# A change to a kernel

A Trainium2 kernel in raw Bass. Each change is traced through the code before it is run; then its result is given, and at the end why.

## The inputs

The reference program's inputs, by name, type and shape:

~~~text
L0_attn_x: float32 [8, 256, 256]
L0_attn_qkv_w: float32 [768, 256]
L0_attn_qkv_norm_w: float32 [256]
L0_attn_proj_w: float32 [256, 256]
L0_attn_proj_norm_w: float32 [256]
L0_attn_norm_w: float32 [256]
L0_attn_s: float32 [16]
L0_ffn_gate_w: float32 [256, 64]
L0_ffn_bias: float32 [64]
L0_ffn_w_gate: float32 [64, 256, 96]
L0_ffn_w_up: float32 [64, 256, 96]
L0_ffn_w_down: float32 [64, 96, 256]
L0_ffn_ws_gate: float32 [256, 96]
L0_ffn_ws_up: float32 [256, 96]
L0_ffn_ws_down: float32 [96, 256]
L0_c: float32 [8, 256]
L0_wmod: float32 [256, 1536]
~~~

## The kernel

This version passes the check below. Parts that the changes do not touch are left out, as marked.

~~~python
from contextlib import ExitStack
import concourse.bass as bass
from concourse import mybir
ALU = mybir.AluOpType
ACT = mybir.ActivationFunctionType
F32 = mybir.dt.float32
BF16 = mybir.dt.bfloat16
U32 = mybir.dt.uint32
AX_X = mybir.AxisListType.X
RADD = bass.bass_isa.ReduceOp.add
P = 128
B, N, C = 8, 256, 256
HEADS, HD = 16, 16
T = 128
NT = N // T
KC = C // P
HPJ = HEADS // KC
E, TOPK, F = 64, 6, 96
# ... lines 19 to 27 left out
PAIRS = E // 2
# ... lines 29 to 51 left out
def seen(eng, sem, count):
    if isinstance(count, int) and count <= 0:
        return
    eng.wait_ge(sem, count)
def adaln_attention_moe(nc, x, qkv_w, qkv_norm_w, proj_w, proj_norm_w, norm_w, s, gate_w, bias,
                        w_gate, w_up, w_down, ws_gate, ws_up, ws_down, c, wmod, out):
    with ExitStack() as ctx:
        def sb(name, shape, dt=F32):
            return ctx.enter_context(nc.sbuf_tensor(name, shape, dt))
        def sem(name):
            return ctx.enter_context(nc.semaphore(name))
# ... lines 63 to 65 left out
        ident = sb("ident", [P, P])
# ... lines 67 to 90 left out
        gate_sb = sb("gate_sb", [P, KC, E])
# ... lines 92 to 123 left out
        oT = sb("oT", [P, NT, KC, T])
        osq = sb("osq", [P, NT, KC, T])
# ... lines 126 to 128 left out
        x2 = [sb(f"x2_{i}", [P, NT, C]) for i in range(2)]
        bn2 = sb("bn2", [P, NT, 6])
        mv2 = sb("mv2", [P, NT, 2])
        ve2 = sb("ve2", [P, NT])
        rstd2 = sb("rstd2", [P, NT])
        z2 = sb("z2", [P, NT, C])
        h2row = [sb(f"h2row{i}", [P, NT, KEYS]) for i in range(HBUF)]
        h2T = sb("h2T", [P, KC, N])
        r_exp = sb("r_exp", [P, NT, E])
# ... lines 138 to 160 left out
        picks = sb("picks", [P, 2 * PAIRS])
        pick_u = sb("pick_u", [P, PAIRS], U32)
        pick_t = sb("pick_t", [P, PAIRS], U32)
        pick_j = sb("pick_j", [P, PAIRS], U32)
        tile_f = sb("tile_f", [P, PAIRS])
        j_f = sb("j_f", [P, PAIRS])
        tok_f = sb("tok_f", [P, PAIRS])
# ... lines 168 to 174 left out
        unramp = neg_gap
# ... lines 176 to 198 left out
        abs_rows, sign_rows = sh_g[0:B], z2[0:B]
        y_in = [flat[:, NT * TOPK * C * i:NT * TOPK * C * (i + 1)].rearrange("p (i j c) -> p i j c", i=NT, j=TOPK)
                for i in range(YBUF)]
        ygb = [z1, z2]
        ps_s = ctx.enter_context(nc.psum_tensor("ps_s", [P, 4, 512], F32))
        ps_o = ctx.enter_context(nc.psum_tensor("ps_o", [P, 512], F32))
        ps_a = ctx.enter_context(nc.psum_tensor("ps_a", [P, 512], F32))
        ps_b = ctx.enter_context(nc.psum_tensor("ps_b", [P, 512], F32))
        ps_c = ctx.enter_context(nc.psum_tensor("ps_c", [P, 512], F32))
        e_xt = [ps_a[:, 0:C], ps_b[:, 0:C]]
        e_gups = [ps_s[:, i, 0:2 * F] for i in range(NBUF)]
        e_hts = [ps_s[0:F, NBUF + i, 0:P] for i in range(NBUF)]
# ... lines 211 to 219 stand in the diff
        q_all q_tp q_step q_w p_mean p_step m_exp m_ct m_mm m_cols m_rows0 m_rows ln1_ve ln1_rstd
        z1_ready xt_done
        hT_ready hsq_ready q_done q_taken k_done k_taken v_done
        v_taken kt_done rr_a rr2_ready eps_ready klam_ready qlam_ready kv_done state_ready sc
        mk pv o_taken os_done f5 f_ready proj_done attn_ready x2_ready ln2_ve ln2_rstd
        z2_ready h2_mul h2_ready h2t_done h2T_ready lg_done lg_exp r1 selbf_ready w_step w_ready
        carry_ready gu_done sg_exp sg1 sh_ready dn_done sh_gated pre_ready pos_done slots_ready hot_ready ramp_ready inv_done picks_added
        unramped ix_ready xtp
# ... lines 228 to 230 left out
        S = {n: sem(n) for n in names}
# ... lines 232 to 246 left out
        def before(v, start):
            return isinstance(v, int) and v < start
        def at_end(v, end):
            return isinstance(v, int) and v >= end
        @block.sync
        def _(sp):
# ... lines 253 to 264 left out
            sp.dma_start(gate_sb[:], gate_w.rearrange("(k p) e -> p k e", p=P)).then_inc(S["ld_shared"], 16)
# ... lines 266 to 303 left out
            for n in range(OBUF // 2):
                sp.wait_ge(S[f"st_put{n}"], 32 * ((PAIRS // 2 - 1 - n) // (OBUF // 2) + 1))
# ... lines 306 to 315 left out
        def _(pool):
# ... lines 317 to 335 left out
            hb = head_block[:].rearrange("p (g e) -> p g e", e=HD)
# ... lines 337 to 368 left out
            def norm2_rows(b):
                pool.wait_ge(S["z2_ready"], b + 1)
# ... lines 371 to 373 left out
                g.tensor_tensor(rows, z2[:], spread(mod_b[b % 2][:, 2], 1, NT), ALU.mult).then_inc(S["h2_mul"], 1)
                pool.wait_ge(S["h2_mul"], b + 1)
                g.tensor_tensor(rows, rows, spread(mod_b[b % 2][:, 1], 1, NT), ALU.add).then_inc(S["h2_ready"], 1)
            def unramp_table():
                g.memset(unramp[:], 0.0).then_inc(S["c_const"], 1)
# ... lines 379 to 382 left out
            def step(s):
# ... lines 384 to 389 left out
                g.tensor_tensor(q_lam[:], qT[:, :, T:2 * T], lam_q[:], ALU.mult).then_inc(S["qlam_ready"], 1)
# ... lines 391 to 406 left out
            def get(q):
                seen(pool, S["xtp"], q + 1 - XBUF)
                seen(pool, S["wcol_ready"], q + 1 - XBUF)
                g.indirect_dma_start(out=xr[q % XBUF], out_offset=None, in_=h2_dram,
                                     in_offset=bass.IndirectOffsetOnAxis(ap=tok_ix[:, q:q + 1], axis=0),
                                     bounds_check=last_row, oob_is_err=False).then_inc(S[f"ld_xr{q % XBUF}"], 16)
# ... lines 413 to 426 left out
        def _(act):
            a = nc.scalar
            a.dma_start(qkv_raw, qkv_w.rearrange("(a p) c -> p a c", p=P)).then_inc(S["ld_qkvw"], 16)
            def copy(out_, in_, scale=1.0):
                return a.activation(out_, in_, ACT.Copy, scale=scale)
# ... lines 432 to 443 left out
            a.activation(lam_rev[:], s_row[:], ACT.Exp, scale=neg_left[:, 0:1]).then_inc(S["c_lam"], 1)
            def norm1_out(b):
                act.wait_ge(S["xt_done"], b + 1)
                seen(act, S["inv_done"], b - 3)
                seen(act, S["v_done"], b)
                seen(act, S["kt_done"], b)
                for j in range(KC):
                    last = a.activation(hT[:, j], ps_a[:, N * j:N * j + N], ACT.Identity,
                                        scale=mod_cols[:, 2 + j, b:b + 1], bias=mod_cols[:, j, b:b + 1])
                last.then_inc(S["hT_ready"], 1)
                act.wait_ge(S["hT_ready"], b + 1)
                a.activation(hsq, hT, ACT.Square).then_inc(S["hsq_ready"], 1)
            def gates(b):
                act.wait_ge(S["w_step"], 3 * b + 3)
                act.wait_ge(S["h2_ready"], b + 1)
                for i in range(NT):
                    last = copy(h2row[b % HBUF][:, i, C:KEYS], w_raw[:, i], w_rec[:, i:i + 1])
                last.then_inc(S["w_ready"], 1)
            def ramps(b, upto):
                act.wait_ge(S["slots_ready"], b + 1)
                seen(act, S["v_done"], min(b + 4, B))
                seen(act, S["inv_done"], b)
                for n in range(upto):
                    last = a.activation(ramp[:, n], rise[:], ACT.Relu, bias=place[:, n // TOPK, n % TOPK:n % TOPK + 1])
                act.wait_ge(S["hot_ready"], b + 1)
                a.activation(hot[:, :, 0], hot[:, :, 0], ACT.Copy, scale=row_ix[:, 0:1]).then_inc(S["ramp_ready"], 1)
# ... lines 470 to 476 stand in the diff
                seen(act, S["sg1"], b)
                a.activation(s_exp[:], gate_bank(b)[0:F, 0:N], ACT.Tanh, scale=0.5).then_inc(S["sg_exp"], 1)
            def norm2_out(b):
# ... lines 480 to 486 stand in the diff
                has_prev = not before(s, 1) and not at_end(s, B + 1)
                cur = not at_end(s, B)
                if cur:
                    a.dma_start(fill_v[s], spread(y_zeros[:], 1, N * TOPK // P)).then_inc(S["st_fill"], 16)
                if cur:
                    act.wait_ge(S["q_done"], s + 1)
                    seen(act, S["qlam_ready"], s)
                    copy(qT[:].rearrange("p j t -> p (j t)"), ps_a[:]).then_inc(S["q_taken"], 1)
                    act.wait_ge(S["k_done"], s + 1)
                    for i in range(2):
                        last = copy(k_eo[i][:].rearrange("p j t -> p (j t)"), ps_b[:], even_odd[:, i:i + 1])
# ... lines 498 to 500 left out
                    copy(v_full[:], ps_c[:, 0:C], rr2[:, 0:1])
                    for tile in range(NT):
                        vv = ps_c[:, C * tile:C * tile + C].rearrange("p (a q d) -> p a q d", q=2, d=HD)
                        for i in range(2):
                            last = copy(v_eo[i][:, tile, :, i], vv[:, :, i], rr2[:, tile:tile + 1])
                    last.then_inc(S["v_taken"], 1)
                if s >= 3:
# ... lines 508 to 524 stand in the diff
            act.wait_ge(S["c_misc"], 1)
# ... lines 526 to 532 stand in the diff
            ramps(B - 2, NT * TOPK)
            tanh_shared(B - 1)
            gates(B - 1)
            ramps(B - 1, RAMPS)
            def pair_step(q):
                if not before(q, 0) and not at_end(q, PAIRS):
# ... lines 539 to 541 left out
                if not before(q, 1) and not at_end(q, PAIRS + 1):
                    act.wait_ge(S["htp"], q)
                    copy(e_ht[(q - 1) % NBUF], e_hts[(q - 1) % NBUF]).then_inc(S["ht_taken"], 1)
                if not before(q, 2):
# ... lines 546 to 549 left out
                    copy(e_out[(q - 2) % OBUF], e_dn[n], wcol[(q - 2) % WBUF][:, 0:1]).then_inc(S["e_evac"], 1)
# ... lines 551 to 556 left out
        def _(dve):
# ... lines 558 to 560 left out
            def norm_stats(b, x_, bn, mv, ve, pre_):
# ... lines 562 to 570 left out
                v.tensor_scalar(ve[:], mv[:, :, 1], EPS_LN, None, ALU.add).then_inc(S[pre_ + "_ve"], 1)
            def norm_apply(b, x_, mv, rstd, z, pre_, z_sem):
                dve.wait_ge(S[pre_ + "_rstd"], b + 1)
                for i in range(NT):
                    last = v.tensor_scalar(z[:, i], x_[i], mv[:, i, 0:1], rstd[:, i:i + 1], ALU.subtract, ALU.mult)
                last.then_inc(S[z_sem], 1)
# ... lines 577 to 588 left out
            v.tensor_scalar(c_sig[:], c_sig[:], 1.0, None, ALU.add).then_inc(S["prologue_step"], 1)
            v.tensor_copy(norm_cols[:], cn_t[:, :, B:B + 3]).then_inc(S["prologue_step"], 1)
            dve.wait_ge(S["prologue_step"], 1)
            v.reciprocal(c_sig[:], c_sig[:]).then_inc(S["prologue_step"], 1)
            dve.wait_ge(S["prologue_step"], 3)
# ... lines 594 to 596 left out
            v.tensor_tensor(q_scale[:, 1], norm_cols[:, :, 1], norm_cols[:, :, 2], ALU.mult).then_inc(S["prologue_step"], 1)
            dve.wait_ge(S["q_all"], 1)
            v.tensor_scalar(w_mean[:, 0:1], ps_b[:, 0:1], 1.0 / (3 * C * C), 1e-5, ALU.mult, ALU.max).then_inc(S["q_step"], 1)
            dve.wait_ge(S["q_step"], 1)
            v.reciprocal(w_inv[:, 0:1], w_mean[:, 0:1]).then_inc(S["q_step"], 1)
            dve.wait_ge(S["prologue_step"], 4)
            dve.wait_ge(S["c_const"], 9)
            v.tensor_scalar(stat_w[:, :, 1], q_scale[:, 0], EPS_F, None, ALU.add).then_inc(S["c_misc"], 1)
# ... lines 605 to 623 left out
            v.tensor_scalar(mc[:, 2 * B:4 * B], ps_o[:, 64 + 2 * B:64 + 4 * B], 1.0, None, ALU.add).then_inc(S["m_cols"], 1)
# ... lines 625 to 628 left out
            v.tensor_scalar(part_bit[:], part_ix[:], HD, None, ALU.bitwise_and).then_inc(S["prologue_step"], 1)
            v.tensor_tensor(s_own[:], s_row[:].rearrange("p (j a) -> p j a", j=KC),
                            spread(head_block[:, 0:P:HD], 1, KC), ALU.mult).then_inc(S["c_own"], 1)
            dve.wait_ge(S["prologue_step"], 5)
            v.tensor_scalar(even_odd[:, 1:2], part_bit[:], 1.0 / HD, None, ALU.mult)
            v.tensor_scalar(even_odd[:, 0:1], part_bit[:], -1.0 / HD, 1.0, ALU.mult, ALU.add).then_inc(S["c_misc"], 1)
            dve.wait_ge(S["c_own"], 1)
            v.tensor_reduce(s_part[:], s_own[:], AX_X, ALU.add).then_inc(S["c_own"], 1)
# ... lines 637 to 641 left out
            v.tensor_scalar(w_mean[:, 1:2], ps_c[:, 0:1], 1.0 / (C * C), 1e-5, ALU.mult, ALU.max).then_inc(S["p_mean"], 1)
# ... lines 643 to 649 left out
            def gate_rows():
                dve.wait_ge(S["m_mm"], 3)
                v.tensor_copy(mod_rows[:, 0:2 * C], ps_a[0:B, :])
                v.tensor_copy(mod_rows[:, 2 * C:4 * C], ps_c[0:B, :]).then_inc(S["m_rows0"], 1)
# ... lines 654 to 656 left out
                v.tensor_scalar(sign_rows[:], gates, 0.0, 2.0, ALU.is_ge, ALU.mult).then_inc(S["prologue_step"], 1)
                v.scalar_tensor_tensor(out=abs_rows[:], in0=gates, scalar=-1.0, in1=gates, op0=ALU.mult,
                                       op1=ALU.max).then_inc(S["prologue_step"], 1)
                dve.wait_ge(S["prologue_step"], 6)
                v.tensor_scalar(sign_rows[:], sign_rows[:], 1.0, None, ALU.subtract).then_inc(S["prologue_step"], 1)
                dve.wait_ge(S["prologue_step"], 8)
                v.scalar_tensor_tensor(out=gates, in0=abs_rows[:], scalar=0.25, in1=sign_rows[:], op0=ALU.max,
                                       op1=ALU.mult).then_inc(S["m_rows"], 1)
            def norm2_columns():
                dve.wait_ge(S["m_mm"], 4)
                v.tensor_copy(mc[:, 4 * B:6 * B], ps_b[:, 0:2 * B])
                v.tensor_scalar(mc[:, 6 * B:8 * B], ps_b[:, 2 * B:4 * B], 1.0, None, ALU.add).then_inc(S["m_cols"], 1)
            def rms(b, par):
                dve.wait_ge(S["kt_done"], b + 1)
                v.tensor_scalar(rr_t[:], ps_a[:, C:C + NT], 1.0 / C, EPS_F, ALU.mult, ALU.add).then_inc(S["rr_a"], 1)
                dve.wait_ge(S["rr_a"], b + 1)
                seen(dve, S["v_taken"], b)
                v.reciprocal(rr2[:], rr_t[:]).then_inc(S["rr2_ready"], 1)
                dve.wait_ge(S["kt_done"], b + 1)
                seen(dve, S["kv_done"], b)
                v.tensor_tensor(k_lam[:].rearrange("p (h d) -> p h d", d=HD),
                                ps_a[:, 0:C].rearrange("p (h d) -> p h d", d=HD), spread(lam_rev[:], 2, HD),
                                ALU.mult).then_inc(S["klam_ready"], 1)
                v.tensor_scalar(eps_o[par][:], rr_t[:], HD * EPS_F * EPS_O, None, ALU.mult).then_inc(S["eps_ready"], 1)
            def state_block(b):
                dve.wait_ge(S["kv_done"], b + 1)
                seen(dve, S["pv"], 2 * b)
                v.tensor_tensor(state[:], ps_b[:, 0:KC * P].rearrange("p (j m) -> p j m", j=KC),
                                spread(head_block[:], 1, KC), ALU.mult).then_inc(S["state_ready"], 1)
            def out_norms(b, par):
                dve.wait_ge(S["os_done"], b + 1)
# ... lines 688 to 694 stand in the diff
                dve.wait_ge(S[f"ld_modb{par}"], 16 * (hb + 1))
                for i in range(NT):
# ... lines 697 to 702 stand in the diff
                norm_stats(b, [x2[par][:, i] for i in range(NT)], bn2, mv2, ve2, "ln2")
            def mask(b, tile):
                dve.wait_ge(S["sc"], 2 * b + tile + 1)
                if tile == 0:
                    seen(dve, S["pv"], 2 * b)
                else:
                    dve.wait_ge(S["pv"], 2 * b + 1)
                v.tensor_tensor(scm[:].rearrange("p r j q t -> p (r j q t)"), ps_s[:].rearrange("p r n -> p (r n)"),
                                decay[:].rearrange("p r j q t -> p (r j q t)"), ALU.mult).then_inc(S["mk"], 1)
            def router_scores(b):
                dve.wait_ge(S["lg_exp"], b + 1)
                v.tensor_scalar(r_den[:], r_exp[:], 1.0, None, ALU.add).then_inc(S["r1"], 1)
                dve.wait_ge(S["r1"], b + 1)
                v.reciprocal(r_sig[:], r_den[:]).then_inc(S["route"], 1)
                dve.wait_ge(S["route"], ROUTE_STEPS * b + 1)
                v.tensor_tensor(r_sc[:], r_sig[:], spread(bias_row[:], 1, NT), ALU.add).then_inc(S["route"], 1)
                dve.wait_ge(S["route"], ROUTE_STEPS * b + 2)
                for i in range(NT):
                    for g_ in range(G):
                        last = v.max(g_top[:, i * G + g_], r_sc[:, i, EG * g_:EG * g_ + EG])
                last.then_inc(S["route"], 1)
            def router_choice(b):
                dve.wait_ge(S["route"], ROUTE_STEPS * b + 3)
                v.tensor_tensor(g_sum[:], g_top[:, :, 0].rearrange("p (i g) -> p i g", i=NT),
                                g_top[:, :, 1].rearrange("p (i g) -> p i g", i=NT), ALU.add).then_inc(S["route"], 1)
# ... lines 728 to 763 left out
                v.tensor_tensor(carry[:, 1], carry[:, 0], sel_bf[:, 0], ALU.add).then_inc(S["carry_ready"], 1)
                dve.wait_ge(S["w_step"], 3 * b + 1)
                v.tensor_reduce(w_sum[:], w_raw[:], AX_X, ALU.add).then_inc(S["w_step"], 1)
                dve.wait_ge(S["w_step"], 3 * b + 2)
                v.reciprocal(w_rec[:], w_sum[:]).then_inc(S["w_step"], 1)
            def shared(b):
# ... lines 770 to 774 left out
                v.scalar_tensor_tensor(out=s_h[:], in0=s_gu[:], scalar=0.5, in1=gate_bank(b)[0:F, N:2 * N], op0=ALU.mult,
                                       op1=ALU.mult).then_inc(S["sh_ready"], 1)
            def shared_out(b, par):
                dve.wait_ge(S["dn_done"], b + 1)
                dve.wait_ge(S["ld_gb"], 16)
                seen(dve, S["pre_ready"], b)
                v.tensor_tensor(sh_g[:], shared_bank(b)[:, 0:NT * C].rearrange("p (i c) -> p i c", i=NT), spread(gb_all[:, b], 1, NT),
                                ALU.mult).then_inc(S["sh_gated"], 1)
                dve.wait_ge(S["sh_gated"], b + 1)
                v.tensor_tensor(pre[:, NT * b:NT * b + NT], sh_g[:], x2[par][:], ALU.add).then_inc(S["pre_ready"], 1)
            def slots(b):
# ... lines 786 to 800 left out
                v.tensor_scalar(pair_key[:], tops, -1.0, MAGIC * P, ALU.mult, ALU.add).then_inc(S["slot_step"], 1)
                dve.wait_ge(S["slot_step"], 5 * b + 4)
                seen(dve, S["ramp_ready"], b)
                v.scalar_tensor_tensor(out=place[:], in0=pair_key[:], scalar=MAGIC * P, in1=tops, op0=ALU.subtract,
                                       op1=ALU.add).then_inc(S["slots_ready"], 1)
# ... lines 806 to 810 left out
                v.tensor_tensor(hot[:, :, 1], hot[:, :, 0], spread(pick_key[:, b], 2, PAIRS), ALU.mult
                                ).then_inc(S["hot_ready"], 1)
            def last_ramps():
                for n in range(RAMPS, NT * TOPK):
                    last = v.tensor_scalar(ramp[:, n], rise[:], place[:, n // TOPK, n % TOPK:n % TOPK + 1], 0.0,
                                           ALU.add, ALU.max)
                last.then_inc(S["hot_ready"], 1)
            def add_picks(b):
                dve.wait_ge(S["inv_done"], b + 1)
                seen(dve, S["picks_added"], b)
                if b == 0:
                    v.tensor_copy(picks[:], ps_c[:, P:P + 2 * PAIRS]).then_inc(S["picks_added"], 1)
                else:
# ... lines 824 to 830 stand in the diff
                v.tensor_scalar(pick_j[:], pick_u[:], 7, None, ALU.bitwise_and).then_inc(S["prologue_step"], 1)
# ... lines 832 to 838 stand in the diff
                dve.wait_ge(S["prologue_step"], 14)
# ... lines 840 to 898 stand in the diff
            slots(B - 2)
            router_choice(B - 1)
# ... lines 901 to 906 stand in the diff
            for b in range(B - 2, B):
                shared_out(b, b % 2)
            def pair_step(q):
                if not at_end(q, PAIRS - 1):
# ... lines 911 to 914 left out
                if not before(q, 0) and not at_end(q, PAIRS):
                    n = q % NBUF
                    dve.wait_ge(S["ge_exp"], q + 1)
                    v.scalar_tensor_tensor(out=e_gu[n], in0=e_exp[n], scalar=1.0, in1=e_gups[n][:, 0:F],
                                           op0=ALU.add, op1=ALU.mult).then_inc(S["silu_step"], 1)
# ... lines 920 to 931 left out
            def half_sums(b):
                y = y_in[b % YBUF]
                dve.wait_ge(S[f"ld_quad{b % YBUF}"], 96 + 16 * NT * (b // YBUF + 1))
                v.tensor_tensor(y[:, :, 0:3], y[:, :, 0:3], y[:, :, 3:6], ALU.add).then_inc(S["y_half"], 1)
            half_sums(0)
            for b in range(B):
# ... lines 938 to 943 left out
                v.tensor_tensor(pre[:, NT * b:NT * b + NT], ygb[b % 2][:], pre[:, NT * b:NT * b + NT],
                                ALU.add).then_inc(S["y_out"], 1)
        @block.tensor
        def _(pe):
            mm = nc.tensor
# ... lines 949 to 963 left out
            mm.matmul(ps_b[:, 0:1], k_lam[:, 0:P], abs_sum[:, 0:1], start=True, stop=True).then_inc(S["q_all"], 1)
# ... lines 965 to 971 left out
            def gate_rows():
# ... lines 973 to 976 left out
                for i, ps in enumerate((ps_a, ps_c)):
                    for k in range(KC):
                        last = mm.matmul(ps[0:B, :], c_cols[:, k], wmod_sb[:, k, 512 * (i + 1):512 * (i + 2)],
                                        start=(k == 0), stop=(k == KC - 1))
                last.then_inc(S["m_mm"], 1)
            def norm2_columns():
                pe.wait_ge(S["state_ready"], 1)
                for i in range(4):
                    for k in range(KC):
                        last = mm.matmul(ps_b[:, B * i:B * i + B], wmod_sb[:, k, 3 * C + P * i:3 * C + P * i + P], c_cols[:, k],
                                        start=(k == 0), stop=(k == KC - 1))
                last.then_inc(S["m_mm"], 1)
# ... lines 989 to 995 stand in the diff
                    for i in range(NT):
                        last = mm.transpose(ps_a[:, N * j + T * i:N * j + T * i + T], z1[:, i, P * j:P * j + P], ident[:])
                last.then_inc(S["xt_done"], 1)
            norm1_transpose(0)
            pe.wait_ge(S["ld_projw"], 16)
            pe.wait_ge(S["m_cols"], 1)
            for k in range(KC):
                for o in range(2):
                    last = mm.transpose(ps_o[:, C * k + P * o:C * k + P * o + P], proj_raw[:, o, P * k:P * k + P], ident[:])
            last.then_inc(S["q_tp"], 1)
            pe.wait_ge(S["q_w"], 1)
            def project_abs():
                pe.wait_ge(S["q_abs"], 2)
                mm.matmul(ps_c[:, 0:1], k_lam[:, 0:P], abs_sum[:, 1:2], start=True, stop=True).then_inc(S["q_all"], 1)
            def project_qkv(b):
                pe.wait_ge(S["hT_ready"], b + 1)
                for j in range(KC):
                    for k in range(KC):
                        last = mm.matmul(ps_a[:, N * j:N * j + N], w_qkv[:, k, P * j:P * j + P], hT[:, k],
                                        start=(k == 0), stop=(k == KC - 1))
# ... lines 1016 to 1022 stand in the diff
                    pe.wait_ge(S["m_cols"], 2)
                for j in range(KC):
                    for k in range(KC):
                        last = mm.matmul(ps_b[:, N * j:N * j + N], w_qkv[:, k, C + P * j:C + P * j + P], hT[:, k],
                                        start=(k == 0), stop=(k == KC - 1))
                last.then_inc(S["k_done"], 1)
                pe.wait_ge(S["q_taken"], b + 1)
                pe.wait_ge(S["hsq_ready"], b + 1)
                pe.wait_ge(S["c_misc"], 1)
                for i in range(NT):
                    for k in range(KC):
                        last = mm.matmul(ps_a[:, C + i:C + i + 1], hsq[:, k, T * i:T * i + T], stat_w[:, 0, 0:1],
                                        start=(k == 0), stop=(k == KC - 1))
# ... lines 1036 to 1042 stand in the diff
                    pe.wait_ge(S["q_w"], 2)
                for i in range(NT):
                    for k in range(KC):
                        last = mm.matmul(ps_c[:, C * i:C * i + C], hT[:, k, T * i:T * i + T], w_qkv[:, k, 2 * C:3 * C],
                                        start=(k == 0), stop=(k == KC - 1))
                last.then_inc(S["v_done"], 1)
            def first_state(b):
                pe.wait_ge(S["klam_ready"], b + 1)
                pe.wait_ge(S["v_taken"], b + 1)
                pe.wait_ge(S["k_taken"], b + 1)
                for j in range(KC):
                    last = mm.matmul(ps_b[:, P * j:P * j + P], k_lam[:, P * j:P * j + P], v_full[:, P * j:P * j + P],
                                    start=True, stop=True)
                last.then_inc(S["kv_done"], 1)
            def out_stats(b):
                pe.wait_ge(S["o_taken"], b + 1)
                for i in range(NT):
                    for k in range(KC):
                        last = mm.matmul(ps_o[:, i:i + 1], osq[:, i, k], stat_w[:, k, 1:2],
                                        start=(k == 0), stop=(k == KC - 1))
                last.then_inc(S["os_done"], 1)
            def project_out(b):
                pe.wait_ge(S["rr_a"], min(b + 2, B))
                pe.wait_ge(S["klam_ready"], min(b + 2, B))
                for i in range(NT):
                    for k in range(KC):
                        last = mm.matmul(ps_a[:, C * i:C * i + C], oT[:, i, k], w_proj[:, k],
                                        start=(k == 0), stop=(k == KC - 1))
                last.then_inc(S["proj_done"], 1)
            def scores(b, tile):
                if tile == 0:
# ... lines 1074 to 1079 stand in the diff
                for j in range(KC):
                    for q in range(2):
                        col = T * (2 * j + q)
                        for r in range(4):
                            last = mm.matmul(ps_s[:, r, col:col + T], k_eo[q][32 * r:32 * r + 32, j, ts],
                                             qT[32 * r:32 * r + 32, j, ts], start=True, stop=True)
                last.then_inc(S["sc"], 1)
            def values(b, tile):
                if tile == 0:
                    seen(pe, S["p_step"], 3 if b == 0 else 0)
                    seen(pe, S["f5"], b)
                    pe.wait_ge(S["v_taken"], b + 1)
                else:
                    pe.wait_ge(S["state_ready"], b + 1)
                    pe.wait_ge(S["qlam_ready"], b + 1)
                pe.wait_ge(S["mk"], 2 * b + tile + 1)
                for j in range(KC):
                    dst = ps_o[:, 256 * tile + T * j:256 * tile + T * j + T]
                    if tile:
                        mm.matmul(dst, state[:, j], q_lam[:, j], start=True, stop=False, skip_group_check=True)
                    for q in range(2):
                        for r in range(4):
                            vq = v_eo[q][:, tile, 4 * j + r].rearrange("p q d -> p (q d)")
                            last = mm.matmul(dst[32 * r:32 * r + 32], vq, scm[:, r, j, q],
                                             start=(q == 0 and not tile), stop=(q == 1), skip_group_check=True)
                last.then_inc(S["pv"], 1)
            def norm2_transpose(b):
# ... lines 1107 to 1129 stand in the diff
                                        start=(k == 0), stop=(k == KC - 1))
# ... lines 1131 to 1145 stand in the diff
                pe.wait_ge(S["carry_ready"], b + 1)
                for i in range(NT):
                    mm.matmul(ps_c[:, E * i:E * i + E], upper[:], sel_bf[:, i], start=True, stop=False)
                    last = mm.matmul(ps_c[:, E * i:E * i + E], ones_bf[:], carry[:, i], start=False, stop=True)
                last.then_inc(S["pos_done"], 1)
            def invert(b):
                pe.wait_ge(S["v_taken"], min(b + 4, B))
                seen(pe, S["picks_added"], b)
                pe.wait_ge(S["ramp_ready"], b + 1)
                for n in range(NT * TOPK):
                    last = mm.matmul(ps_c[:, P:P + 2 * PAIRS], ramp[:, n], hot[:, n].rearrange("p a q -> p (a q)"),
# ... lines 1157 to 1202 stand in the diff
            invert(B - 3)
            gate_up(B - 1)
            positions(B - 1)
            invert(B - 2)
            pe.wait_ge(S["hot_ready"], B + 1)
# ... lines 1208 to 1215 stand in the diff
            pe.wait_ge(S["slots_ready"], B)
            def pair_step(q):
                if not at_end(q, PAIRS - 1):
                    n = (q + 1) % NBUF
# ... lines 1220 to 1222 left out
                    for k in range(KC):
                        last = mm.transpose(e_xt[n][:, P * k:P * k + P], xr[x][:, k:C:KC], ident[:])
                    last.then_inc(S["xtp"], 1)
                if not before(q, 0) and not at_end(q, PAIRS):
# ... lines 1227 to 1237 left out
                if not before(q, 1) and not at_end(q, PAIRS + 1):
                    n = (q - 1) % NBUF
                    pe.wait_ge(S["gh_ready"], q)
                    mm.transpose(e_hts[n], e_h[n], ident[:]).then_inc(S["htp"], 1)
# ... lines 1242 to 1249 left out
            pe.wait_ge(S["e_evac"], PAIRS)
            pe.wait_ge(S["xt_taken"], PAIRS)
# ... lines 1252 to 1276 left out
~~~

## The check

Each version is built for the chip and then run in the instruction-level simulator with its race detector on. The run must end, and the outputs must be finite and agree with the reference within bounds. A version can fail by a data race, a semaphore race, a deadlock, NaN or inf, wrong values, a read of memory that it has not written, or a refusal by the build. The simulator fills memory that was never written with NaN and refuses most reads of bytes that still belong to an earlier tile.

## Change 1, to the kernel above

~~~diff
--- before.py
+++ after.py
@@ -211,9 +211,9 @@
         ysum = [ps_a, ps_b]
         e_dn = [ps_c[:, 0:C], ps_o[:, 0:C]]
         def shared_bank(b):
-            return ps_s[:, b - (B - 3)] if b >= B - 3 else ps_b
+            return ps_o if b == B - 1 else ps_b
         def gate_bank(b):
-            return {B - 2: ps_o, B - 1: ps_s[:, 3]}.get(b, ps_c)
+            return ps_s[:, 3] if b == B - 1 else ps_s[:, 2]
         names = """
         prologue_step ln1_step ln2_step silu_step slot_step route ld_small ld_c ld_wmod ld_wmod_gates ld_qkvw
         ld_projw ld_shared ld_modb0 ld_modb1 ld_gb st_fill st_mod st_none st_h0 st_h1 st_h2 st_out c_const c_own c_decay0 c_decay c_lam c_misc q_abs
@@ -470,7 +470,7 @@
             def exponentials(b):
                 act.wait_ge(S["lg_done"], b + 1)
                 seen(act, S["r1"], b)
-                a.activation(r_exp[:].rearrange("p i e -> p (i e)"), ps_b[:, 0:NT * E], ACT.Exp,
+                a.activation(r_exp[:].rearrange("p i e -> p (i e)"), ps_s[:, 1, 0:NT * E], ACT.Exp,
                              scale=-1.0).then_inc(S["lg_exp"], 1)
             def tanh_shared(b):
                 act.wait_ge(S["gu_done"], b + 1)
@@ -480,7 +480,7 @@
                 act.wait_ge(S["h2t_done"], b + 1)
                 act.wait_ge(S["m_cols"], 2)
                 for j in range(KC):
-                    last = a.activation(h2T[:, j], ps_a[:, N * j:N * j + N], ACT.Identity,
+                    last = a.activation(h2T[:, j], ps_s[:, 0, N * j:N * j + N], ACT.Identity,
                                         scale=mod_cols[:, 6 + j, b:b + 1], bias=mod_cols[:, 4 + j, b:b + 1])
                 last.then_inc(S["h2T_ready"], 1)
             def step(s, par, h, hp):
@@ -508,17 +508,15 @@
                     ramps(s - 3, NT * TOPK)
                 if s >= 2:
                     gates(s - 2)
-                if has_prev:
+                act.wait_ge(S["pv"], 2 * s + 2)
+                copy(oT[:].rearrange("p i j t -> p (i j t)"), ps_o[:])
+                a.activation(osq[:].rearrange("p i j t -> p (i j t)"), ps_o[:], ACT.Square).then_inc(S["o_taken"], 1)
+                if s >= 1:
                     norm2_out(s - 1)
-                if has_prev:
+                if s < B - 1:
+                    norm1_out(s + 1)
+                if s >= 1:
                     exponentials(s - 1)
-                if cur:
-                    act.wait_ge(S["pv"], 2 * s + 2)
-                    copy(oT[:].rearrange("p i j t -> p (i j t)"), ps_o[:])
-                    a.activation(osq[:].rearrange("p i j t -> p (i j t)"), ps_o[:], ACT.Square).then_inc(S["o_taken"], 1)
-                if not at_end(s, B - 1):
-                    norm1_out(s + 1)
-                if has_prev and s < B - 1:
                     tanh_shared(s - 1)
             act.wait_ge(S["m_cols"], 1)
             norm1_out(0)
@@ -526,7 +524,6 @@
             act.wait_ge(S["c_const"], 10)
             token_steps(step, B - 1)
             ramps(B - 3, NT * TOPK)
-            tanh_shared(B - 2)
             norm2_out(B - 1)
             exponentials(B - 1)
             gates(B - 2)
@@ -688,7 +685,7 @@
                 dve.wait_ge(S["eps_ready"], b + 1)
                 v.scalar_tensor_tensor(out=fin[:], in0=ps_o[:, 0:NT], scalar=1.0 / C, in1=eps_o[par][:],
                                        op0=ALU.mult, op1=ALU.add).then_inc(S["f5"], 1)
-            def residual(b, par, hb):
+            def residual_scaled(b, par, hb):
                 dve.wait_ge(S["f_ready"], b + 1)
                 dve.wait_ge(S["proj_done"], b + 1)
                 seen(dve, S["pre_ready"], b - 1)
@@ -697,6 +694,7 @@
                     last = v.scalar_tensor_tensor(out=x2[par][:, i], in0=ps_a[:, C * i:C * i + C], scalar=fac[:, i:i + 1],
                                                   in1=mod_b[par][:, 0], op0=ALU.mult, op1=ALU.mult)
                 last.then_inc(S["attn_ready"], 1)
+            def residual(b, par):
                 dve.wait_ge(S["attn_ready"], b + 1)
                 v.tensor_tensor(x2[par][:], x2[par][:], x_all[:, NT * b:NT * b + NT], ALU.add).then_inc(S["x2_ready"], 1)
                 dve.wait_ge(S["x2_ready"], b + 1)
@@ -824,7 +822,7 @@
                     v.tensor_tensor(picks[:], picks[:], ps_c[:, P:P + 2 * PAIRS], ALU.add).then_inc(S["picks_added"], 1)
             def indices():
                 dve.wait_ge(S["unramped"], 1)
-                v.tensor_scalar(pick_u[:], ps_b[:, PAIRS:2 * PAIRS], -1.0, float(P), ALU.mult,
+                v.tensor_scalar(pick_u[:], ps_a[:, PAIRS:2 * PAIRS], -1.0, float(P), ALU.mult,
                                 ALU.add).then_inc(S["prologue_step"], 1)
                 dve.wait_ge(S["prologue_step"], 9)
                 v.tensor_scalar(pick_t[:], pick_u[:], 248, None, ALU.bitwise_and).then_inc(S["prologue_step"], 1)
@@ -832,7 +830,7 @@
                 dve.wait_ge(S["prologue_step"], 10)
                 v.tensor_scalar(tile_f[:], pick_t[:], P / 8.0, None, ALU.mult).then_inc(S["prologue_step"], 1)
                 dve.wait_ge(S["prologue_step"], 12)
-                v.tensor_tensor(tok_f[:], ps_b[:, 0:PAIRS], tile_f[:], ALU.add).then_inc(S["prologue_step"], 1)
+                v.tensor_tensor(tok_f[:], ps_a[:, 0:PAIRS], tile_f[:], ALU.add).then_inc(S["prologue_step"], 1)
                 dve.wait_ge(S["prologue_step"], 13)
                 v.tensor_copy(tok_ix[:], tok_f[:]).then_inc(S["ix_ready"], 1)
                 v.tensor_scalar(j_f[:], pick_j[:], 1.0, None, ALU.mult).then_inc(S["prologue_step"], 1)
@@ -840,59 +838,54 @@
                 v.scalar_tensor_tensor(out=y_ix[:], in0=tok_f[:], scalar=float(TOPK), in1=j_f[:], op0=ALU.mult,
                                        op1=ALU.add).then_inc(S["ix_ready"], 1)
             def step(s, par, h, hp):
-                cur, nxt = not at_end(s, B), not at_end(s, B - 1)
-                has_prev = not before(s, 1) and not at_end(s, B + 1)
-                has_two = not before(s, 2)
-                if has_two:
+                if s >= 2:
                     router_scores(s - 2)
-                if s >= 3:
-                    shared_out(s - 3, 1 - par)
-                if nxt:
+                if s < B - 1:
                     norm1_stats(s + 1)
-                if has_two:
+                if s >= 2:
                     shared(s - 2)
-                if has_prev:
+                if s >= 1:
                     out_norms(s - 1, 1 - par)
-                if has_two:
+                if s >= 2:
                     router_choice(s - 2)
-                if cur:
-                    rms(s, par)
-                if cur:
-                    mask(s, 0)
-                if cur:
-                    state_block(s)
-                if before(s, 1):
+                rms(s, par)
+                mask(s, 0)
+                state_block(s)
+                if s == 0:
                     gate_rows()
-                if has_prev:
-                    residual(s - 1, 1 - par, hp)
-                if nxt:
+                if s >= 1:
+                    residual_scaled(s - 1, 1 - par, hp)
+                mask(s, 1)
+                if s == 0:
+                    norm2_columns()
+                if s >= 1:
+                    residual(s - 1, 1 - par)
+                if s < B - 1:
                     norm1_apply(s + 1)
-                if has_prev:
-                    seen(dve, S["h2_mul"], s - 1)
-                    seen(dve, S["h2t_done"], s - 1)
-                    norm_apply(s - 1, [x2[1 - par][:, i] for i in range(NT)], mv2, rstd2, z2, "ln2", "z2_ready")
-                if cur:
-                    mask(s, 1)
-                if before(s, 1):
-                    norm2_columns()
+                if s >= 1:
+                    norm2_apply(s - 1, 1 - par)
                 if s >= 3:
                     add_picks(s - 3)
-                if has_two:
+                if s >= 2:
                     slots(s - 2)
+                    if s < B - 1:
+                        shared_out(s - 2, par)
+            def norm2_apply(b, par):
+                seen(dve, S["h2_mul"], b)
+                seen(dve, S["h2t_done"], b)
+                norm_apply(b, [x2[par][:, i] for i in range(NT)], mv2, rstd2, z2, "ln2", "z2_ready")
             dve.wait_ge(S["c_lam"], 1)
             dve.wait_ge(S["c_decay"], 1)
             dve.wait_ge(S["c_const"], 10)
             dve.wait_ge(S["ld_shared"], 80)
             token_steps(step, B - 1)
             par, hb = (B - 1) % 2, (B - 1) // 2
+            out_norms(B - 1, par)
             router_scores(B - 2)
-            out_norms(B - 1, par)
-            shared_out(B - 3, par)
-            residual(B - 1, par, hb)
+            residual_scaled(B - 1, par, hb)
+            residual(B - 1, par)
             shared(B - 2)
-            seen(dve, S["h2_mul"], B - 1)
-            seen(dve, S["h2t_done"], B - 1)
-            norm_apply(B - 1, [x2[par][:, i] for i in range(NT)], mv2, rstd2, z2, "ln2", "z2_ready")
+            norm2_apply(B - 1, par)
             router_choice(B - 2)
             router_scores(B - 1)
             add_picks(B - 3)
@@ -901,6 +894,7 @@
             add_picks(B - 2)
             slots(B - 1)
             last_ramps()
+            shared_out(B - 3, par)
             add_picks(B - 1)
             indices()
             shared(B - 1)
@@ -989,7 +983,7 @@
             def norm1_transpose(b):
                 pe.wait_ge(S["z1_ready"], b + 1)
                 seen(pe, S["m_rows0"], min(b, 1))
-                seen(pe, S["h2T_ready"], b - 1)
+                seen(pe, S["attn_ready"], b - 1)
                 seen(pe, S["rr_a"], b)
                 seen(pe, S["klam_ready"], b)
                 for j in range(KC):
@@ -1016,7 +1010,6 @@
                 last.then_inc(S["q_done"], 1)
                 if b == 0:
                     project_abs()
-                seen(pe, S["lg_exp"], b - 1)
                 seen(pe, S["sh_gated"], b - 2)
                 seen(pe, S["state_ready"], b)
                 if b == 1:
@@ -1036,7 +1029,8 @@
                 for k in range(KC):
                     last = mm.matmul(ps_a[:, 0:C], hT[:, k, 0:T], w_qkv[:, k, C:2 * C], start=(k == 0), stop=(k == KC - 1))
                 last.then_inc(S["kt_done"], 1)
-                seen(pe, S["sh_ready"], b - 1)
+                seen(pe, S["slots_ready"], b - 2)
+                seen(pe, S["picks_added"], b - 3)
                 seen(pe, S["v_taken"], b)
                 if b == 0:
                     pe.wait_ge(S["p_mean"], 1)
@@ -1074,6 +1068,8 @@
                     pe.wait_ge(S["k_taken"], b + 1)
                     pe.wait_ge(S["q_taken"], b + 1)
                     seen(pe, S["mk"], 2 * b)
+                    seen(pe, S["lg_exp"], b - 1)
+                    seen(pe, S["sh_ready"], b - 1)
                 else:
                     pe.wait_ge(S["mk"], 2 * b + 1)
                 ts = slice(T * tile, T * tile + T)
@@ -1107,23 +1103,16 @@
                 pe.wait_ge(S["z2_ready"], b + 1)
                 for j in range(KC):
                     for i in range(NT):
-                        last = mm.transpose(ps_a[:, N * j + T * i:N * j + T * i + T], z2[:, i, P * j:P * j + P], ident[:])
+                        last = mm.transpose(ps_s[:, 0, N * j + T * i:N * j + T * i + T], z2[:, i, P * j:P * j + P], ident[:])
                 last.then_inc(S["h2t_done"], 1)
             def logits(b):
                 pe.wait_ge(S["h2T_ready"], b + 1)
-                seen(pe, S["state_ready"], min(b + 2, B) if isinstance(b, int) else b + 2)
-                seen(pe, S["sh_gated"], min(b - 1, B - 3))
                 for i in range(NT):
                     for k in range(KC):
-                        last = mm.matmul(ps_b[:, E * i:E * i + E], h2T[:, k, T * i:T * i + T], gate_sb[:, k],
+                        last = mm.matmul(ps_s[:, 1, E * i:E * i + E], h2T[:, k, T * i:T * i + T], gate_sb[:, k],
                                         start=(k == 0), stop=(k == KC - 1))
                 last.then_inc(S["lg_done"], 1)
             def gate_up(b):
-                if b < B - 2:
-                    seen(pe, S["slots_ready"], b)
-                    seen(pe, S["picks_added"], b - 2)
-                elif b == B - 2:
-                    pe.wait_ge(S["f5"], B)
                 for g_ in range(2):
                     for k in range(KC):
                         last = mm.matmul(gate_bank(b)[0:F, N * g_:N * g_ + N], ws_gu[:, k, g_], h2T[:, k],
@@ -1131,15 +1120,17 @@
                 last.then_inc(S["gu_done"], 1)
             def shared_down(b):
                 pe.wait_ge(S["sh_ready"], b + 1)
-                if b < B - 3:
-                    pe.wait_ge(S["lg_exp"], b + 2)
+                if b < B - 2:
+                    pe.wait_ge(S["state_ready"], b + 3)
+                else:
+                    pe.wait_ge(S["sh_gated"], B - 2)
+                    pe.wait_ge(S["f5"], B)
                 for i in range(NT):
                     last = mm.matmul(shared_bank(b)[:, C * i:C * i + C], s_h[:, T * i:T * i + T], ws_d[:], start=True, stop=True)
                 last.then_inc(S["dn_done"], 1)
             def positions(b):
                 pe.wait_ge(S["v_taken"], min(b + 3, B))
                 if b >= B - 2:
-                    pe.wait_ge(S["sh_ready"], B - 2)
                     pe.wait_ge(S["slots_ready"], b)
                     pe.wait_ge(S["picks_added"], b - 1)
                 pe.wait_ge(S["selbf_ready"], b + 1)
@@ -1157,46 +1148,36 @@
                                     start=(n == 0), stop=(n == NT * TOPK - 1))
                 last.then_inc(S["inv_done"], 1)
             def step(s, par, h, hp):
-                cur, nxt = not at_end(s, B), not at_end(s, B - 1)
-                has_prev = not before(s, 1) and not at_end(s, B + 1)
-                has_two = not before(s, 2)
-                if has_prev:
-                    out_stats(s - 1)
-                if cur:
-                    project_qkv(s)
-                    scores(s, 0)
-                if before(s, 1):
+                project_qkv(s)
+                scores(s, 0)
+                if s == 0:
                     gate_rows()
                     pe.wait_ge(S["q_w"], 3)
                     pe.wait_ge(S["ld_shared"], 80)
-                if has_prev:
+                if s >= 1:
                     project_out(s - 1)
-                if cur:
-                    first_state(s)
-                    values(s, 0)
-                    scores(s, 1)
-                if has_two:
+                first_state(s)
+                values(s, 0)
+                scores(s, 1)
+                if s >= 2:
                     positions(s - 2)
                 if s >= 3:
                     invert(s - 3)
-                if before(s, 1):
+                if s >= 2:
+                    shared_down(s - 2)
+                values(s, 1)
+                if s == 0:
                     norm2_columns()
-                if has_prev:
+                if s < B - 1:
+                    norm1_transpose(s + 1)
+                if s >= 1:
                     norm2_transpose(s - 1)
-                if has_prev:
+                out_stats(s)
+                if s >= 1:
                     logits(s - 1)
-                if cur:
-                    values(s, 1)
-                if has_two:
-                    shared_down(s - 2)
-                if nxt:
-                    norm1_transpose(s + 1)
-                if has_prev and s < B - 1:
                     gate_up(s - 1)
             token_steps(step, B - 1)
-            out_stats(B - 1)
             project_out(B - 1)
-            gate_up(B - 2)
             norm2_transpose(B - 1)
             logits(B - 1)
             positions(B - 2)
@@ -1208,8 +1189,8 @@
             invert(B - 1)
             pe.wait_ge(S["picks_added"], B)
             pe.wait_ge(S["c_const"], 14)
-            pe.wait_ge(S["lg_exp"], B)
-            mm.matmul(ps_b[:, 0:2 * PAIRS], unramp[:], picks[:], start=True, stop=True).then_inc(S["unramped"], 1)
+            pe.wait_ge(S["attn_ready"], B)
+            mm.matmul(ps_a[:, 0:2 * PAIRS], unramp[:], picks[:], start=True, stop=True).then_inc(S["unramped"], 1)
             for b in range(B - 2, B):
                 shared_down(b)
             pe.wait_ge(S["pre_ready"], B)
~~~

### Trace

1. The diff in order.
 - Banks: `shared_bank` becomes `ps_o` for B-1, else `ps_b`. `gate_bank` becomes `ps_s[:, 3]` for B-1, else `ps_s[:, 2]`.
 - ACT: `exponentials` reads `ps_s` bank 1 and `norm2_out` bank 0. `step` puts the `oT`/`osq` copies first, then `norm2_out(s-1)`, `norm1_out(s+1)`, `exponentials(s-1)`, `tanh_shared(s-1)`. The tail loses `tanh_shared(B-2)`.
 - DVE: `residual` is split into `residual_scaled` and `residual`. `indices` reads `ps_a`. `step` is reordered, with `shared_out(s-2)` at its end only while `s < B-1`. In the tail, `shared_out(B-3, par)` moves from before the residual to after `last_ramps()`.
 - PE waits: `norm1_transpose` waits `attn_ready`; the k projection loses `lg_exp`; the v projection waits `slots_ready` and `picks_added`; `scores` gains `lg_exp` and `sh_ready`.
 - PE work: `norm2_transpose`, `logits` and `gate_up` target `ps_s`. `shared_down` has new waits. `step` is reordered, `out_stats(s)` moves into step s, and `unramp` writes `ps_a`.

2. Do `ps_s` banks 0 to 2 survive the scores? Step s writes all four banks in `scores(s, 0)` and `scores(s, 1)`. `values(s, 1)` waits `mk` 2s+2, so both masks have read them before `norm2_transpose(s-1)` writes bank 0, `logits(s-1)` bank 1 and `gate_up(s-1)` bank 2. The next step's `scores(s+1, 0)` waits `lg_exp` s and `sh_ready` s. At s=3 that is 3 and 3, meaning `exponentials(2)` and `shared(2)`. `norm2_out(2)` is earlier on ACT, and `logits(2)` had waited for its `h2T_ready`. The banks are ordered in the loop.

3. Could those new waits close a cycle? `scores(4, 0)` needs `sh_ready` 3, from `shared(2)` in DVE step 4, ahead of `rms(4)` and `mask(4, 0)`. It needs `tanh_shared(2)`, at the end of ACT step 3, which needs `gate_up(2)`, at the end of PE step 3. No printed link leads back to `scores(4, 0)`. Lines 770 to 774 inside `shared` are left out.

4. `ps_a`: `norm1_transpose(s+1)` waits `attn_ready` s, given by `residual_scaled(s-1)`, plus `rr_a` and `klam_ready` s+1. Each DVE reader of the bank has finished. `project_out(s-1)` before it waits `rr_a` and `klam_ready` min(s+1, 8). The late `unramp` matmul waits `attn_ready` 8, the last reader.

5. `ps_o`: `out_stats(s)` waits `o_taken` s+1, so both ACT copies are over. `values(s+1, 0)` waits `f5` s+1, given by `out_norms(s)` at the head of DVE step s+1. `oT` is rewritten in ACT step s after `pv` 2s+2; `project_out(s-1)` precedes `values(s, 1)` on PE, and matmuls complete in program order by the Trainium skill's TensorE page. Both the bank and the buffer hold.

6. `ps_c`: the v projection at step s waits `slots_ready` s-2 (`slots(s-3)`) and `picks_added` s-3 (`add_picks(s-4)`), the last users in step s-1. Within a step, `slots(s-2)` comes after `add_picks(s-3)` on DVE, which waits `inv_done` s-2, so it does not read beside the invert matmuls.

7. `ps_b`: `shared_down(s-2)` waits `state_ready` s+1, after `state_block(s)`. The k projection of step s+1 waits `sh_gated` s-1, which `shared_out(s-2)` in DVE step s supplies. At s=7 the k projection needs 5, from `shared_out(4)` in step 6. It passes.

8. How many `shared_out` calls are made before each wait on `pre_ready`? Each call ends in `.then_inc(S["pre_ready"], 1)`. The new step contains `if s < B - 1: shared_out(s - 2, par)` under `if s >= 2`. With B=8 the calls are:
 - s=2 gives b=0;
 - s=3 gives b=1;
 - s=4, 5, 6 give b=2, 3, 4;
 - s=7 gives none.

 The body of `token_steps` is left out, but the tail continues with `out_norms(B-1)` and `router_scores(B-2)`, and the PE tail with `project_out(B-1)`, so its printed use covers s=0 to 7. After the loop `pre_ready` is 5.

9. Who waits on it? `residual_scaled(b, par, hb)` keeps `seen(dve, S["pre_ready"], b - 1)`, protecting `x2[par]` from being overwritten before `shared_out(b-2)` reads it. Loop values:
 - step 3 runs b=2 and waits 1; `shared_out(0)` in step 2 gave it.
 - step 5 runs b=4 and waits 3; calls 0 to 2 are done.
 - step 7 runs b=6 and waits 5; calls 0 to 4 are done.

10. The tail now reads `out_norms(B - 1, par)`, `router_scores(B - 2)`, `residual_scaled(B - 1, par, hb)`. Here b=7, so the wait is `pre_ready >= 6`, while the value is 5. The sixth increment belongs to `shared_out(5)`, which is `shared_out(B - 3, par)`. That call stands after `last_ramps()`, later on the same DVE stream. In the old tail it stood just before `residual(B-1, par, hb)`, and the old loop had reached b=4 by s=7, so 6 was present.

11. Could another engine supply the sixth? `shared_out(b)` itself waits `pre_ready` b, and PE's tail waits `pre_ready` B: exactly one increment per block, all from `shared_out`. No other printed line increments it. `seen` skips only counts of 0 or less, so 6 becomes a real `wait_ge`. VectorE's stream cannot go past the wait to reach the later call.

12. What follows from the stop? `attn_ready` stays at 7, `z2_ready` never reaches 8, so PE stays in `norm2_transpose(B-1)` and ACT in `norm2_out(B-1)`. Nothing downstream feeds back into `pre_ready`. Without this wait the write to `x2[1]` would destroy block 5's residual; with it the result is a stop rather than wrong data.

13. Tail places beyond it, briefly: `shared_down(B-2)` waits `sh_gated` 6 and `f5` 8, and `shared_out(B-3)` precedes on DVE without needing that matmul. `gate_up(B-1)` uses bank 3, last read by the masks. These add no earlier fault.

14. Weighing: the self-wait on DVE after the last loop step is certain on every schedule. The loop's new bank uses each found a closing wait in steps 2 to 7, so no race is expected ahead of it; left-out lines keep a small doubt. The forecast is a deadlock at `residual_scaled(7)`, waiting for `pre_ready` 6 with 5 reached.

Verdict before the run: it deadlocks (chance of passing: 3 in 100).

### Result

The version deadlocked.

~~~text
DeadlockException: Deadlock detected!
simulate(): machine quiescent with 30 timeline(s) still parked — deadlock:
  Core 0: DVE waits for an instruction of its own.
  Core 0: DVE is stuck at I-2308 (EventSemaphore, just before kernel.py:694): pre_ready (Sem192) is 5 and must be >= 6. DVE I-2479 (TensorTensor, kernel.py:782) would add 1, but comes 114 instructions after this wait, on the same engine; 2 more instructions would add to it.
~~~

## Trying a fix

Step 10 found this fault: `residual_scaled(B - 1, par, hb)` needs `pre_ready` 6 and finds 5, the message's two numbers. The sixth increment is the message's line 782 in `shared_out(B - 3, par)`, so that call must precede the wait; the 2 further instructions are blocks 6 and 7.

~~~diff
--- before.py
+++ after.py
@@ -883,4 +883,5 @@
             out_norms(B - 1, par)
             router_scores(B - 2)
+            shared_out(B - 3, par)
             residual_scaled(B - 1, par, hb)
             residual(B - 1, par)
@@ -895,5 +896,4 @@
             slots(B - 1)
             last_ramps()
-            shared_out(B - 3, par)
             add_picks(B - 1)
             indices()
~~~

`shared_out(5)` needs `dn_done` 6, which `shared_down(5)` gives in PE step 7 from `sh_ready` 6 and `state_ready` 8, both supplied by DVE step 7. It then reads `x2[1]` before block 7 overwrites it, and `pre_ready` reaches 6. `sh_gated` 6 merely arrives earlier, with eight increments in all. The risk is a tail fault behind the deadlock, in left-out lines or the new `ps_a` and `ps_s` uses; none shows in the printed order. Chance of passing: 88 in 100.

The patched version passed the check.

The pass confirms that `shared_out(B - 3, par)` before `residual_scaled(B - 1, par, hb)` ends the deadlock, and that no second fault shows in the check; the patched version was not run on a chip. The patch cures the fault and gives up only the change's late place for this call. Removing the guard `if s < B - 1` and the tail call together would be another place to mend; no run tested that.

## Why change 1 failed

The deciding rule comes from the code and the message: a wait cannot be met by a later instruction of its own in-order stream. Before the change, `shared_out(B - 3, par)` stood before `residual(B - 1, par, hb)`, which protected both the count and the rows of block 5 in `x2[1]`. A chip would hang too (not run); the Trainium skill's debugging page names unsatisfiable waits as a cause of hangs.

The trace in hindsight. The forecast was right, with the reported cause. Steps 8, 10 and 11 decided it, and they hold.

Step 5 is false in "given by `out_norms(s)` at the head of DVE step s+1": in step 1 `norm1_stats` precedes it, in steps 2 to 6 `router_scores`, `norm1_stats` and `shared` do, in step 7 `router_scores` and `shared` do, and for s = 7 the call is in the tail. The wait on `f5` at s+1 still protects `ps_o`.

Steps 3 and 6 rested on left-out lines of `shared` and `slots`, and step 8 on the left-out body of `token_steps`. The reported count agrees with step 8's 5; it does not by itself show the loop's range, since s=7 adds nothing to it. The pass of the patched version shows that the rest of the change has no deadlock or race left that the check finds. The trace named no second fault.

To carry over. When a software-pipelined loop drops a call from its last step and the tail makes it up, count that call's increments up to each tail wait. Check that the made-up call stands before any wait for it on its own engine.
